# A change to a kernel

A Trainium2 kernel in raw Bass. Each change is traced through the code before it is run; then its result is given, and at the end why.

## The inputs

From the reference program:

~~~python
kernel_name = 'mk_prb_d1_jaxref_r8_5c19c8'
_drawn_inputs = setup_inputs
def setup_inputs(seed: int=0):
    np.random.seed(seed)
    _w = jnp.asarray
    def _L0_attn_setup():
        import jax, jax.numpy as jnp
        import numpy as np
        D_MODEL = 256
        N_HEADS = 16
        HEAD_DIM = D_MODEL // N_HEADS
        B, T = (2, 256)
        key = jax.random.key(seed)
        ks = jax.random.split(key, 9)
        s = 0.02
        x = jax.random.normal(ks[0], (B, T, D_MODEL), dtype=jnp.float32)
        Wq = jax.random.normal(ks[1], (N_HEADS, D_MODEL, HEAD_DIM), dtype=jnp.float32) * s
        bq = jax.random.normal(ks[2], (N_HEADS, HEAD_DIM), dtype=jnp.float32) * s
        Wk = jax.random.normal(ks[3], (N_HEADS, D_MODEL, HEAD_DIM), dtype=jnp.float32) * s
        bk = jax.random.normal(ks[4], (N_HEADS, HEAD_DIM), dtype=jnp.float32) * s
        Wv = jax.random.normal(ks[5], (N_HEADS, D_MODEL, HEAD_DIM), dtype=jnp.float32) * s
        bv = jax.random.normal(ks[6], (N_HEADS, HEAD_DIM), dtype=jnp.float32) * s
        Wo = jax.random.normal(ks[7], (D_MODEL, D_MODEL), dtype=jnp.float32) * s
        bo = jax.random.normal(ks[8], (D_MODEL,), dtype=jnp.float32) * s
        return {'x': x, 'Wq': Wq, 'bq': bq, 'Wk': Wk, 'bk': bk, 'Wv': Wv, 'bv': bv, 'Wo': Wo, 'bo': bo}
    _L0_attn_in = _L0_attn_setup()
    def _L0_ffn_setup():
        import jax, jax.numpy as jnp
        import numpy as np
        NUM_EXPERTS = 8
        TOP_K = 2
        HIDDEN = 256
        INTER = 256
        SWIGLU_LIMIT = 7.0
        BATCH, SEQ = (4, 256)
        key = jax.random.key(seed)
        k0, k1, k2, k3, k4 = jax.random.split(key, 5)
        x = jax.random.normal(k0, (BATCH, SEQ, HIDDEN), jnp.float32)
        Wr = jax.random.normal(k1, (HIDDEN, NUM_EXPERTS), jnp.float32) * 0.02
        Wg = jax.random.normal(k2, (NUM_EXPERTS, HIDDEN, INTER), jnp.float32) * 0.02
        Wu = jax.random.normal(k3, (NUM_EXPERTS, HIDDEN, INTER), jnp.float32) * 0.02
        Wd = jax.random.normal(k4, (NUM_EXPERTS, INTER, HIDDEN), jnp.float32) * 0.02
        return {'hidden_states': x, 'Wr': Wr, 'Wg': Wg, 'Wu': Wu, 'Wd': Wd}
    _L0_ffn_in = _L0_ffn_setup()
    _d = {'L0_attn_x': _L0_attn_in['x'], 'L0_attn_Wq': _L0_attn_in['Wq'], 'L0_attn_bq': _L0_attn_in['bq'], 'L0_attn_Wk': _L0_attn_in['Wk'], 'L0_attn_bk': _L0_attn_in['bk'], 'L0_attn_Wv': _L0_attn_in['Wv'], 'L0_attn_bv': _L0_attn_in['bv'], 'L0_attn_Wo': _L0_attn_in['Wo'], 'L0_attn_bo': _L0_attn_in['bo'], 'L0_ffn_Wr': _L0_ffn_in['Wr'], 'L0_ffn_Wg': _L0_ffn_in['Wg'], 'L0_ffn_Wu': _L0_ffn_in['Wu'], 'L0_ffn_Wd': _L0_ffn_in['Wd']}
    _x0 = _d['L0_attn_x']
    _d['L0_attn_x'] = jax.random.normal(jax.random.fold_in(jax.random.key(seed), 1), (2, 1024, 256), dtype=_x0.dtype)
    del _x0
    return _d
def setup_inputs(seed=0):
    import zlib
    import numpy as np
    out = dict(_drawn_inputs(seed))
    spreads = {}
    factors = {'L0_attn_Wq': 8.0,
     'L0_attn_bq': 8.0,
     'L0_attn_Wk': 8.0,
     'L0_attn_bk': 64.0,
     'L0_attn_Wv': 6.421,
     'L0_attn_bv': 8.0,
     'L0_attn_Wo': 5.035,
     'L0_attn_bo': 9.348,
     'L0_ffn_Wr': 5.46,
     'L0_ffn_Wg': 4.738,
     'L0_ffn_Wu': 4.684,
     'L0_ffn_Wd': 4.687}
    for name, (base, spread) in spreads.items():
        noise = np.random.default_rng([zlib.crc32(name.encode()), seed]).standard_normal(out[name].shape)
        drawn = base * np.exp(spread * noise) if base else spread * noise
        out[name] = jnp.asarray(drawn.astype(out[name].dtype))
    for name, factor in factors.items():
        out[name] = (out[name] * factor).astype(out[name].dtype)
    return out
~~~

## The kernel

This version passes the check below. Parts that the changes do not touch are left out, as marked.

~~~python
from contextlib import ExitStack
import concourse.bass as bass
import numpy as np
from concourse import mybir
F32 = mybir.dt.float32
BF16 = mybir.dt.bfloat16
I32 = mybir.dt.int32
U32 = mybir.dt.uint32
ALU = mybir.AluOpType
ACT = mybir.ActivationFunctionType
AX = mybir.AxisListType
P = 128
B, T, D = 2, 1024, 256
H, HD = 16, 16
E, F = 8, 256
N = B * T
NT = N // P
TB = T // P
DC = D // P
EPS = 1e-5
SCALE = HD ** -0.5
LIMIT = 7.0
NEG = -3.0e38
BANK = 512
UH = 4
# ... lines 26 to 34 stand in the diff
VROW = H * VW + 32 - VW
STEPS = [(c, j) for c in range(T // BANK) for j in range((c + 1) * BANK // P)]
NS = len(STEPS)
CHUNKS = [(h, i, s) for h in range(UH) for i in range(TB) for s in range(i * P // BANK + 1)]
# ... lines 39 to 52 stand in the diff
    t0 = max(P * j, BANK * c)
    return t0, BANK * (c + 1) - t0
def diagonal(n):
    c, j = STEPS[n]
# ... lines 57 to 69 stand in the diff
            if not starts or s - starts[-1] >= TILE_GAP:
                starts.append(s)
        done += weight[s]
# ... lines 73 to 86 stand in the diff
        if m % 3 == 2 and side:
            plan += [side.pop(0)]
    plan += side + [("negate", 0), ("neg", 0), ("load", 2), ("top",)]
    last_slot = NS * UNITS * SPS
    beside = [[] for _ in range(last_slot)]
    def at(slot, *stages):
        beside[min(slot, last_slot - 1)].extend(stages)
    at(1, ("route",))
    at(2, ("place",))
    for k in range(8):
        s = SPS * (k + 1) + 1
        at(s, ("qk_first", 8 + k))
        at(s + 1, ("qk", 8 + k))
        at(s + 2, ("qk_lo", 8 + k))
# ... lines 101 to 118 stand in the diff
            at(s, ("gather", i + 2))
        at(s + 3, ("moe_gu_first", i))
        at(s + 4, ("moe_gu", i))
# ... lines 122 to 131 stand in the diff
    chunk_at = [i * lead * SPS // NCH if i < NCH else SPS * (lead + (i - NCH) // 4) + (i - NCH) % 4
                for i in range(len(naturals))]
    chunks = [[] for _ in range(last_slot)]
    for s, stage in zip(chunk_at, naturals):
        chunks[s].append(stage)
    for g in range(NS * UNITS):
        u, n = divmod(g, NS)
        half = (u, 0) if n == 5 else (u - 1, 1) if n == 1 and u else None
        for q in range(SPS):
# ... lines 141 to 148 left out
            plan += beside[slot]
            if q == 0 and n == NS - 2 and u + 1 < UNITS:
                plan += [("neg", u + 1)]
            if q == 0 and n == 0 and u and u + 2 < UNITS:
                plan += [("load", u + 2)]
            if g and n in (4, 0) and q == UH:
# ... lines 155 to 162 stand in the diff
def bank_of(stage):
    kind = stage[0]
    if kind in ("xnt",):
        return stage[2] % 2
    if kind in ("qk", "v"):
# ... lines 168 to 174 stand in the diff
FILL_AT = {st: (bank, n) for bank in range(2) for n, st in enumerate(FILLS[bank])}
def build(nc, x_d, wqk_d, wvr_d, bqk_d, bv_d, wo_d, bo_d, wgu_d, wd_d, out_d):
    with ExitStack() as ctx:
        def sb(name, shape, dt=F32):
            return ctx.enter_context(nc.sbuf_tensor(name, shape, dt))
# ... lines 180 to 186 stand in the diff
        xnt_moe = sb("xnt", [P, DC, N])
        wqk = sb("wqk", [P, 2, DC, H * HD])
# ... lines 189 to 195 stand in the diff
        vareps = sb("vareps", [P, NT])
        rstd = sb("rstd", [P, NT])
        neghalf = sb("neghalf", [P, 4])
        stage = sb("stage", [P, 2, PARTS, T], BF16)
        resid = sb("resid", [P, 2, BANK])
        v = sb("v", [P, NT, VROW])
        packq = sb("packq", [P, SLOTS, UH, T], BF16)
        packk = sb("packk", [P, SLOTS, UH, T], BF16)
# ... lines 204 to 214 left out
        yt = sb("yt", [P, 2, DC, P])
# ... lines 216 to 224 left out
        lg = sb("lg", [P, NT, E])
        top = sb("top", [P, NT, E])
# ... lines 227 to 230 left out
        gate = sb("gate", [P, NT, 2])
# ... lines 232 to 238 left out
        place = sb("place", [P, NT, E])
# ... lines 240 to 250 left out
        token = sb("token", [P, MAX_TILES], I32)
        wgu = sb("wgu", [P, E * DC * 2 * F])
        wd = xnt_moe[:, :, :].rearrange("p c n -> p (c n)")
        xg = sb("xg", [P, 2, D])
        xgt = sb("xgt", [P, 2, DC, P])
        tanh = sb("tanh", [P, 2, F])
# ... lines 257 to 264 stand in the diff
        ps_w = ctx.enter_context(nc.psum_tensor("ps_w", [P, 2, BANK], F32))
        filled = [sem(f"filled{i}") for i in range(2)]
        freed = [sem(f"freed{i}") for i in range(2)]
        x_in = [sem(f"x_in{q}") for q in range(4)]
        wqk_in = sem("wqk_in")
        wvr_in = sem("wvr_in")
        wo_in = sem("wo_in")
# ... lines 272 to 275 left out
        first_rows = sem("first_rows")
# ... lines 277 to 280 left out
        xn_out = sem("xn_out")
        xnt_ready = sem("xnt_ready")
        qk_hi = sem("qk_hi")
        qk_mid = sem("qk_mid")
# ... lines 285 to 290 stand in the diff
        max_done = sem("max_done")
        neg_step = sem("neg_step")
        neg_cols = sem("neg_cols")
        neg_in = [sem(f"neg_in{i}") for i in range(SLOTS)]
# ... lines 295 to 300 left out
        sum_step = sem("sum_step")
        route_step = sem("route_step")
# ... lines 303 to 308 left out
        list_in = sem("list_in")
        eid_ready = sem("eid_ready")
        token_ready = sem("token_ready")
        gather_in = [sem(f"gather_in{i}") for i in range(2)]
# ... lines 313 to 319 stand in the diff
            bank, n = FILL_AT[stage]
            if n:
                pe.wait_ge(freed[bank], n)
            return bank, filled[bank]
        def wait_filled(eng, stage):
            bank, n = FILL_AT[stage]
            eng.wait_ge(filled[bank], n + 1)
            return bank
        def wait_freed(eng, stage):
            bank, n = FILL_AT[stage]
            eng.wait_ge(freed[bank], n + 1)
        def walk(stages):
# ... lines 332 to 363 stand in the diff
                    dst = packq[MAXROW + part:MAXROW + part + 1, u % SLOTS, :, :]
                    sp.dma_start(dst.rearrange("o h (i t) -> o (h i) t", t=P),
                                 negt[32 * part:32 * part + 32, :]).then_inc(neg_in[u % SLOTS], 16)
            def load_wgu(e):
                w = E * DC * 2 * F // 8
                sp.dma_start(wgu[:, w * e:w * (e + 1)], wgu_d[:, w * e:w * (e + 1)]).then_inc(wgu_in, 16)
            def load_wd(e):
                w = E * DC * D // 8
                if e == 0:
                    for k in range(QKS - 2, QKS):
                        wait_freed(sp, ("qk", k))
                    for t in range(NT - 2, NT):
                        wait_freed(sp, ("v", t))
                sp.dma_start(wd[:, w * e:w * (e + 1)], wd_d[:, w * e:w * (e + 1)]).then_inc(wd_in, 16)
            def load_list():
                sp.wait_ge(list_out, 16 * 2 * NT)
                sp.dma_start(slots[:, :], slot_d.rearrange("(p i) o -> p (i o)", p=P)).then_inc(list_in, 16)
            def load_z(t):
                if t == 0:
                    for s in range(2):
# ... lines 384 to 395 stand in the diff
                sp.dma_start(out_d[P * t:P * (t + 1), :], x[:, t, :]).then_inc(out_done, 16)
            def store_xn(q):
                sp.wait_ge(xn_ready, 4 * (q + 1))
                sp.dma_start(xn_d[P * 4 * q:P * 4 * (q + 1), :].rearrange("(t p) d -> p t d", p=P),
# ... lines 400 to 403 left out
            sp.wait_ge(consts, 1)
            sp.dma_start(slot_d.rearrange("(p c) o -> p (c o)", p=P), padv[:, :]).then_inc(list_init, 16)
            walk({"ln": store_xn, "store": store, "load": load, "neg": neg_rows, "wgu": load_wgu, "wd": load_wd,
                  "list_load": load_list, "z_load": load_z, "out": store_out})
            sp.wait_ge(out_done, 16 * NT)
        @block.gpsimd
        def _(pool):
            steps = [0]
            def chain(ins):
                ins.then_inc(const_step, 1)
                steps[0] += 1
                pool.wait_ge(const_step, steps[0])
# ... lines 416 to 444 left out
            pool.memset(packk[MAXROW:KROWS, 1:, :, :], 1.0).then_inc(consts, 1)
# ... lines 446 to 452 left out
            def gather(i):
# ... lines 454 to 456 left out
                if i >= 2:
                    wait_filled(pool, ("moe_x", i - 2))
# ... lines 459 to 466 left out
            def mask(g, h):
                u, n = divmod(g, NS)
                if h == UH - 1 and diagonal(n):
                    pool.wait_ge(probs_ready, UH * (g + 1))
                    cols = probs[:, g % 2, :, 0:P]
                    pool.affine_select(out=cols, in_=cols, compare_op=ALU.is_ge, fill=0.0, base=0,
                                       pattern=[[0, UH], [1, P]], channel_multiplier=-1).then_inc(probs_masked, 1)
            def zero_rows(u):
                if u >= SLOTS:
                    pool.wait_ge(scores_ready, UH * NS * (u - SLOTS + 1))
                    pool.wait_ge(probs_masked, DIAG[NS] * (u - 2))
                    pool.memset(packq[MAXROW:KROWS, u % SLOTS, :, :], 0.0).then_inc(maxrow_zero, 1)
                    pool.wait_ge(maxrow_zero, u - SLOTS + 1)
            walk({"list": place_tokens, "gather": gather, "scatter": scatter, "s": mask, "load": zero_rows})
        @block.scalar
        def _(act):
            def copy_xnt(q, c):
                bank = wait_filled(act, ("xnt", q, c))
                act.copy(xnt_moe[:, c, 4 * P * q:4 * P * (q + 1)], ps_w[:, bank, :]).then_inc(freed[bank], 1)
            def qk_hi_part(k):
                _, grp, op, n = qk_tile(k)
                w = k // 2
                if k == 0:
                    act.wait_ge(wqk_in, 32)
# ... lines 491 to 501 stand in the diff
            def exps(g, h):
                _, width = step_span(g % NS)
                k = UH * g + h
                act.wait_ge(scores_ready, k + 1)
# ... lines 506 to 509 left out
                act.activation(probs[:, g % 2, h, 0:width], ps_s[:, k % 3, 0:width], ACT.Exp, scale=SCALE)\
                   .then_inc(probs_ready, 1)
            def copy_y(u, c):
                act.wait_ge(pv_done, NS * u + (4 if c == 0 else NS))
                if 2 * u + c:
                    wait_filled(act, ("y_t", *divmod(2 * u + c - 1, 2)))
# ... lines 516 to 523 stand in the diff
                if i >= 2:
                    wait_filled(act, ("moe_gu", i - 2))
                act.copy(xgt[:, i % 2, :, :], ps_w[:, bank, 0:D].rearrange("p (c t) -> p c t", c=DC)).then_inc(freed[bank], 1)
            def silu_gate(i):
                bank = wait_filled(act, ("moe_gu", i))
                if i >= 2:
                    wait_freed(act, ("moe_gu", i - 2))
                act.activation(tanh[:, i % 2, :], ps_w[:, bank, 0:F], ACT.Tanh, scale=0.5).then_inc(tanh_ready, 1)
            def copy_hidt(i):
# ... lines 533 to 535 left out
                act.copy(hidt[:, i % 2, :, :], ps_w[:, bank, 0:F].rearrange("p (c t) -> p c t", c=DC)).then_inc(freed[bank], 1)
            def copy_yo(i):
                bank = wait_filled(act, ("moe_y", i))
                if i >= 2:
                    act.wait_ge(scatter_out[i % 2], 16 * (i // 2))
                act.mul(yo[:, i % 2, :], ps_w[:, bank, 0:D], 0.5).then_inc(freed[bank], 1)
# ... lines 542 to 551 stand in the diff
            count = {}
            def chain(s, ins):
                ins.then_inc(s, 1)
                count[s.name] = count.get(s.name, 0) + 1
                dve.wait_ge(s, count[s.name])
            def layernorm(q):
# ... lines 558 to 564 left out
                dve.tensor_scalar(vareps[:, span_rows(q)], mv[:, span_rows(q), 1], EPS, None, ALU.add).then_inc(var_ready, 1)
                dve.wait_ge(rstd_ready, q + 1)
                for t in range(4 * q, 4 * q + 4):
                    dve.tensor_scalar(xn[:, t, :], x[:, t, :], mv[:, t, 0:1], rstd[:, t:t + 1], ALU.subtract, ALU.mult)\
                       .then_inc(xn_ready, 1)
            def qk_resid_part(k):
                _, grp, op, n = qk_tile(k)
                bank, _ = FILL_AT[("qk", k)]
                dve.wait_ge(qk_hi, k + 1)
# ... lines 574 to 595 stand in the diff
                width = min(P * (i + 1) - BANK * s, BANK)
                into = mxa[:, u % 2, h, i:i + 1] if s == 0 else mxb[:, u % 2, h, i - TB // 2:i - TB // 2 + 1]
                if n == 0:
                    dve.wait_ge(consts, 3)
                dve.wait_ge(nat_ready, n + 1)
                if s == i * P // BANK:
# ... lines 602 to 607 left out
            def negate_max(u):
# ... lines 609 to 616 left out
                dve.tensor_tensor(negm[:, 2, :, :], negr[:, :, :], negm[:, 1, :, :], ALU.subtract).then_inc(neg_cols, 1)
            def copy_neg(u):
                bank = wait_filled(dve, ("neg", u))
                if u:
                    dve.wait_ge(neg_in[(u - 1) % SLOTS], 16 * PARTS * ((u - 1) // SLOTS + 1))
                dve.tensor_copy(negt[0:96, :], ps_w[0:96, bank, 0:P // 2].bitcast(BF16)).then_inc(freed[bank], 1)
            def normalise(u, c):
                bank = wait_filled(dve, ("y_t", u, c))
# ... lines 625 to 646 stand in the diff
                for t in range(NT - 2, NT):
                    wait_freed(dve, ("v", t))
                dve.wait_ge(consts, CONSTS)
                for t in range(NT):
                    ins = dve.max(top[:, t, :], lg[:, t, :])
                chain(route_step, ins)
                for t in range(NT):
                    ins = dve.max_index(topi[:, t, :], top[:, t, :], lg[:, t, :])
                dve.tensor_tensor(dl[:, :], top[:, :, 1], top[:, :, 0], ALU.subtract).then_inc(gate_logit, 1)
                chain(route_step, ins)
                chain(route_step, dve.tensor_copy(topf[:, :, :], topi[:, :, 0:2]))
                for k in range(2):
                    ins = dve.tensor_tensor(hot[:, k, :, :], iota8[:, :].unsqueeze(1).to_broadcast([P, NT, E]),
                                            topf[:, :, k:k + 1].to_broadcast([P, NT, E]), ALU.is_equal)
                chain(route_step, ins)
                dve.tensor_tensor(hots[:, :, :], hot[:, 0, :, :], hot[:, 1, :, :], ALU.add).then_inc(hots_ready, 1)
            def place_slots():
                wait_filled(dve, ("route",))
# ... lines 665 to 672 left out
                for k in range(2):
                    ins = dve.tensor_tensor(prod[:, k, :, :], hot[:, k, :, :], place[:, :, :], ALU.mult)
                ins.then_inc(freed[0], 1)
                wait_freed(dve, ("route",))
# ... lines 677 to 680 left out
                dve.scalar_tensor_tensor(pos[:, :, :], posrow[:, :, :], float(MAX_TILES), postile[:, :, :],
                                         ALU.mult, ALU.add).then_inc(pos_ready, 1)
                chain(route_step, dve.tensor_tensor(below[:, :, :], iota_t[:, :].unsqueeze(2).to_broadcast([P, MAX_TILES, E]),
                                                    tend[:, :].unsqueeze(1).to_broadcast([P, MAX_TILES, E]), ALU.is_ge))
                chain(route_step, dve.tensor_reduce(eidf[:, :], below[:, :, :], op=ALU.add, axis=AX.X))
                dve.tensor_scalar(eid[:, :], eidf[:, :], float(E - 1), None, ALU.min).then_inc(eid_ready, 1)
                dve.wait_ge(gate_exp, 1)
# ... lines 688 to 697 stand in the diff
                dve.tensor_scalar(token[:, :], clip[:, :], 1, None, ALU.logical_shift_right).then_inc(token_ready, 1)
            def hidden(i):
                bank, _ = FILL_AT[("moe_gu", i)]
                dve.wait_ge(tanh_ready, i + 1)
                if i >= 2:
                    wait_filled(dve, ("moe_h", i - 2))
                chain(hid_step, dve.scalar_tensor_tensor(tanh[:, i % 2, :], tanh[:, i % 2, :], 1.0, ps_w[:, bank, 0:F],
# ... lines 705 to 717 stand in the diff
            def transpose_xn(q, c):
                if q == 0 and c == 0:
                    pe.wait_ge(consts, 2)
                bank, full = wait_room(pe, ("xnt", q, c))
# ... lines 722 to 724 left out
                ins.then_inc(full, 1)
            def qk_product(k, c):
                b, grp, op, n = qk_tile(k)
                bank, _ = FILL_AT[("qk", k)]
                cols = slice(T * b + BANK * n, T * b + BANK * (n + 1))
# ... lines 730 to 740 stand in the diff
                qk_product(k, 1).then_inc(filled[FILL_AT[("qk", k)][0]], 1)
            def project_v(t):
                if t == 0:
                    pe.wait_ge(wvr_in, 32)
                if t == TB:
                    for c in range(DC):
                        wait_freed(pe, ("xnt", 3, c))
                bank, full = wait_room(pe, ("v", t))
# ... lines 749 to 751 left out
                ins.then_inc(full, 1)
            def route():
                pe.wait_ge(hots_ready, 1)
                bank, full = wait_room(pe, ("route",))
                pe.matmul(ps_w[:, bank, 0:P], lower[:, :], hots[:, :, :], start=True, stop=False, skip_group_check=True)
                for t in range(NT - 1):
                    left = NT - 1 - t
                    pe.matmul(ps_w[:, bank, E * (t + 1):P].rearrange("p (t e) -> p t e", e=E), ones[:, :],
                              hots[:, t:t + 1, :].to_broadcast([P, left, E]), start=False, stop=t == NT - 2,
                              skip_group_check=True)
                for t in range(NT):
# ... lines 763 to 775 stand in the diff
                    if u >= SLOTS:
                        pe.wait_ge(maxrow_zero, u - SLOTS + 1)
                if n >= 2:
                    pe.wait_ge(max_done, n - 1)
                pe.matmul(ps_m[:, n % 2, 0:width], packq[0:KROWS, u % SLOTS, h, P * i:P * (i + 1)],
                          packk[0:KROWS, u % SLOTS, h, BANK * s:BANK * s + width], start=True, stop=True)\
                  .then_inc(nat_ready, 1)
            def transpose_neg(u):
                pe.wait_ge(neg_cols, u + 1)
                bank, full = wait_room(pe, ("neg", u))
                pe.transpose(ps_w[0:96, bank, 0:P // 2].bitcast(BF16), negm[:, :, :, :].rearrange("p a h i -> p (a h i)"),
                             identb[:, :]).then_inc(full, 1)
            def scores(g, h):
                u, n = divmod(g, NS)
                t0, width = step_span(n)
                j = STEPS[n][1]
                k = UH * g + h
                if n == 0 and h == 0:
                    pe.wait_ge(neg_in[u % SLOTS], 16 * PARTS * (u // SLOTS + 1))
                if k >= 3:
                    pe.wait_ge(probs_ready, k - 2)
                pe.matmul(ps_s[:, k % 3, 0:width], packk[0:KROWS, u % SLOTS, h, P * j:P * (j + 1)],
                          packq[0:KROWS, u % SLOTS, h, t0:t0 + width], start=True, stop=True).then_inc(scores_ready, 1)
            def weigh_v(g):
                u, n = divmod(g, NS)
                c, j = STEPS[n]
                t0, width = step_span(n)
                b, gr = divmod(u, G)
                if g == 0:
                    pe.wait_ge(v_ready, NT)
                pe.wait_ge(probs_ready, UH * (g + 1))
                if diagonal(n):
                    pe.wait_ge(probs_masked, DIAG[NS] * u + DIAG[n + 1])
# ... lines 809 to 811 left out
                for h in range(UH):
                    at = VW * (UH * gr + h)
# ... lines 814 to 816 left out
            def transpose_y(u, c):
                pe.wait_ge(y_raw, 2 * u + c + 1)
                bank, full = wait_room(pe, ("y_t", u, c))
                for t in range(4):
# ... lines 821 to 828 stand in the diff
                ins.then_inc(full, 1)
            def project(t):
                if t == 0:
                    pe.wait_ge(wo_in, 32)
                wait_freed(pe, ("proj_t", t))
                bank, full = wait_room(pe, ("proj", t))
                for c in range(DC):
                    ins = pe.matmul(ps_w[:, bank, 0:D], yt[:, t % 2, c, :], wo[:, c, :], start=c == 0, stop=c == DC - 1)
                ins.then_inc(full, 1)
            def transpose_rows(i):
                pe.wait_ge(gather_in[i % 2], 16 * (i // 2 + 1))
                bank, full = wait_room(pe, ("moe_x", i))
                for c in range(DC):
                    ins = pe.transpose(ps_w[:, bank, P * c:P * (c + 1)], xg[:, i % 2, P * c:P * (c + 1)], ident[:, :])
                ins.then_inc(full, 1)
            def gu_product(i, c):
                bank, _ = FILL_AT[("moe_gu", i)]
# ... lines 846 to 848 left out
            def gate_up_first(i):
# ... lines 850 to 854 left out
                wait_freed(pe, ("moe_x", i))
                wait_room(pe, ("moe_gu", i))
                gu_product(i, 0)
            def gate_up(i):
                gu_product(i, 1).then_inc(filled[FILL_AT[("moe_gu", i)][0]], 1)
            def transpose_hidden(i):
                wait_freed(pe, ("moe_gu", i))
                bank, full = wait_room(pe, ("moe_h", i))
                for c in range(DC):
                    ins = pe.transpose(ps_w[:, bank, P * c:P * (c + 1)], hid[:, i % 2, P * c:P * (c + 1)], ident[:, :])
                ins.then_inc(full, 1)
            def down(i):
                wait_freed(pe, ("moe_h", i))
                bank, full = wait_room(pe, ("moe_y", i))
                for c in range(DC):
# ... lines 870 to 881 stand in the diff
    import concourse.bacc as bacc
    from concourse.bass_utils import run_bass_kernel_spmd
    a = {k: np.asarray(val) for k, val in inputs.items()}
    def chunked(w):
# ... lines 886 to 899 stand in the diff
        "wd": experts(a["L0_ffn_Wd"]),
    }
    arrays = {f"in_{k}": np.ascontiguousarray(val) for k, val in arrays.items()}
    nc = bacc.Bacc("TRN2", target_bir_lowering=False, num_devices=1)
    args = {k: nc.dram_tensor(f"in_{k}", _SHAPES[k], F32, kind="ExternalInput").ap() for k in _SHAPES}
# ... lines 905 to 909 left out
~~~

## The check

Each version is built for the chip and then run in the instruction-level simulator with its race detector on. The run must end, and the outputs must be finite and agree with the reference within bounds. A version can fail by a data race, a semaphore race, a deadlock, NaN or inf, wrong values, a read of memory that it has not written, or a refusal by the build. The simulator fills memory that was never written with NaN and refuses most reads of bytes that still belong to an earlier tile.

## Change 1, to the kernel above

~~~diff
--- before.py
+++ after.py
@@ -26,9 +26,8 @@
 G = H // UH
 UNITS = B * G
 PARTS = 3
-Q_PARTS = (0, 1, 2, 0, 1, 0)
-K_PARTS = (0, 0, 0, 1, 1, 2)
-MAXROW = HD * len(Q_PARTS)
+RUNS = ((0, 0, 0, 3), (3 * HD, 1, 0, 2), (5 * HD, 2, 0, 1))
+MAXROW = 6 * HD
 KROWS = MAXROW + PARTS
 SLOTS = 3
 VW = HD + 1
@@ -39,14 +38,16 @@
 NCH = len(CHUNKS)
 SPS = UH + 1
 NCH_COLS = sum(min(P * (i + 1) - BANK * s, BANK) for _, i, s in CHUNKS)
-STEP_COLS = 8500
+STEP_COLS = 9500
 TILE_GAP = 6
 QKS = B * 2 * (H * HD // P) * (T // BANK)
+ZS = 6
+LATE = NT - 4
 MAX_TILES = 2 * N // P + E - 1
 PAD = 4 * N
 CONSTS = 6
-LIST_FROM, LIST_TO = 3 * SPS, 12 * SPS
-EXPERTS_FROM, EXPERTS_TO = 17 * SPS, 86 * SPS
+LIST_FROM, LIST_TO = 2 * SPS, 9 * SPS
+EXPERTS_FROM, EXPERTS_TO = 11 * SPS, 84 * SPS
 SUM_FROM = EXPERTS_TO + 8
 def step_span(n):
     c, j = STEPS[n]
@@ -57,13 +58,15 @@
     return P * j >= BANK * c
 DIAG = [sum(diagonal(m) for m in range(n)) for n in range(NS + 1)]
 def qk_tile(k):
-    return k // 8, k // 4 % 2, k // 2 % 2, k % 2
-def tile_starts(taken):
+    return k // 8, k // 4 % 2, k % 2, k // 2 % 2
+def stored(k, part):
+    return part if qk_tile(k)[2] else PARTS - 1 - part
+def tile_starts():
     weight = {}
     for s in range(EXPERTS_FROM, EXPERTS_TO):
         width = step_span(s // SPS % NS)[1]
         natural = 4 * NCH_COLS // NCH if s // SPS < NS * (UNITS - 1) - 2 else 0
-        weight[s] = 0 if s in taken else max(STEP_COLS - 2 * UH * width - natural, 0)
+        weight[s] = max(STEP_COLS - 2 * UH * width - natural, 0)
     total, done, starts = sum(weight.values()), 0, []
     for s in weight:
         if done * MAX_TILES >= len(starts) * total and weight[s] and len(starts) < MAX_TILES:
@@ -73,14 +76,13 @@
     assert len(starts) == MAX_TILES, len(starts)
     return starts
 def make_plan():
-    plan = [("ln", 0), ("ln", 1)] + [("xnt", q, c) for q in range(2) for c in range(DC)]
+    plan = [("ln", 0)] + [("xnt", 0, c) for c in range(DC)] + [("ln", 1)]
     def qk(k):
         return [("qk_first", k), ("qk", k), ("qk_lo", k)]
-    for k in range(4):
-        plan += qk(k)
-    plan += [("store", 0), ("store", 1), ("load", 0), ("ln", 2)] + qk(4) + qk(5)
+    plan += qk(0) + qk(1) + [("store", 0)] + [("xnt", 1, c) for c in range(DC)] + qk(2) + qk(3)
+    plan += [("store", 1), ("load", 0), ("ln", 2)] + qk(4) + qk(5)
     plan += [("store", 2), ("ln", 3), ("v", 0), ("v", 1)] + qk(6) + qk(7) + [("store", 3), ("load", 1)]
-    plan += [("xnt", q, c) for q in range(2, 4) for c in range(DC)] + [("v", 2), ("v", 3)]
+    plan += [("xnt", q, c) for q in range(2, 4) for c in range(DC)] + [("v", 2), ("v", 3), ("bias",)]
     side = [("v", t) for t in range(4, NT)]
     for m in range(NCH):
         plan += [("nat", 0, m)]
@@ -101,18 +103,14 @@
         if k % 2:
             at(s + 3, ("store", 4 + k // 2))
     for k in range(8):
-        at(SPS * (k + 9), ("wgu", k))
-        at(SPS * (k + 9) + 3, ("wd", k))
+        at(SPS * (k + 1), ("wgu", k))
+        at(SPS * 9 + 3 + k, ("wd", k))
     for i in range(NT):
         at(LIST_FROM + i * (LIST_TO - LIST_FROM) // NT, ("list", i))
     at(LIST_TO + 2, ("list_load",))
-    at(LIST_TO + 14, ("token",))
-    at(LIST_TO + 15, ("gather", 0), ("gather", 1))
-    project_from = SPS * (G * NS + 1) + 2
-    for t in range(TB):
-        at(project_from + 2 * t, ("proj_t", t))
-        at(project_from + 2 * t + 1, ("proj", t))
-    starts = tile_starts(range(project_from - 4, project_from + 2 * TB))
+    at(LIST_TO + 6, ("token",))
+    at(LIST_TO + 7, ("gather", 0), ("gather", 1))
+    starts = tile_starts()
     for i, s in enumerate(starts):
         at(s, ("moe_x", i))
         if i + 2 < MAX_TILES:
@@ -122,10 +120,18 @@
         at(s + 5, ("moe_hid", i))
         at(s + 7, ("moe_h", i))
         at(s + 9, ("moe_y", i), ("scatter", i))
+    taken = [s + 3 for s in starts]
+    for t in range(LATE):
+        half_done = SPS * ((G * (t // TB) + G - 1) * NS + (6 if t % TB < 4 else NS + 2))
+        s = half_done + t % 4 * (3 if t >= TB else 6)
+        while s + 1 in taken:
+            s += 1
+        at(s, ("proj_t", t))
+        at(s + 1, ("proj", t))
     for t in range(NT):
         at(SUM_FROM + t * (last_slot - SUM_FROM - 12) // NT, ("z_load", t))
         at(SUM_FROM + t * (last_slot - SUM_FROM - 12) // NT + 9, ("sum", t))
-        if t < TB:
+        if t < LATE:
             at(SUM_FROM + t * (last_slot - SUM_FROM - 12) // NT + 9, ("out", t))
     naturals = [("nat", u, m) for u in range(1, UNITS) for m in range(NCH)]
     lead = NS - 2
@@ -155,8 +161,8 @@
                 plan += [("y_copy", (g - 1) // NS, 0 if n == 4 else 1)]
     last = UNITS - 1
     plan += [("pv", NS * UNITS - 1), ("y_copy", last, 1), ("y_t", last, 1), ("norm", last, 1)]
-    plan += [("proj_t", TB)]
-    for t in range(TB, NT):
+    plan += [("proj_t", LATE)]
+    for t in range(LATE, NT):
         plan += ([("proj_t", t + 1)] if t + 1 < NT else []) + [("proj", t), ("out", t)]
     return plan
 PLAN = make_plan()
@@ -168,7 +174,7 @@
         return stage[1] % 2
     if kind in ("route", "neg", "y_t", "moe_h", "moe_y", "proj_t"):
         return 0
-    if kind in ("moe_x", "moe_gu", "proj"):
+    if kind in ("bias", "moe_x", "moe_gu", "proj"):
         return 1
     return None
 FILLS = [[st for st in PLAN if bank_of(st) == bank] for bank in range(2)]
@@ -180,7 +186,7 @@
         def sem(name):
             return ctx.enter_context(nc.semaphore(name))
         xn_d = nc.dram_tensor("xn_rows", [N, D], F32).ap()
-        qk_d = nc.dram_tensor("qk_parts", [2, PARTS, H, HD, N], BF16).ap()
+        qk_d = nc.dram_tensor("qk_parts", [2, 2, PARTS, HD, H // 2, N], BF16).ap()
         slot_d = nc.dram_tensor("slot_values", [MAX_TILES * P, 1], I32).ap()
         z_d = nc.dram_tensor("expert_rows", [2 * N, D], F32).ap()
         x = sb("x", [P, NT, D])
@@ -189,7 +195,7 @@
         wvr = sb("wvr", [P, DC, H * HD + E])
         wo = sb("wo", [P, DC, D])
         bqk = sb("bqk", [P, 2, 2])
-        bv = sb("bv", [P, H * HD])
+        bv = sb("bv", [P, DC])
         bo = sb("bo", [P, D])
         stats = sb("stats", [P, NT, 6])
         mv = sb("mv", [P, NT, 2])
@@ -257,8 +263,7 @@
         hid = sb("hid", [P, 2, F])
         hidt = sb("hidt", [P, 2, DC, P])
         yo = sb("yo", [P, 2, D])
-        z = stage[:, :, :, :].rearrange("p a b t -> p (a b t)").bitcast(F32)[:, 0:2 * 2 * 2 * D // 2]
-        z = z.rearrange("p (r k d) -> p r k d", r=2, k=2)
+        z = stage[:, :, :, :].rearrange("p a b t -> p (a b t)").bitcast(F32).rearrange("p (r k d) -> p r k d", k=2, d=D)
         ps_s = ctx.enter_context(nc.psum_tensor("ps_s", [P, 3, BANK], F32))
         ps_m = ctx.enter_context(nc.psum_tensor("ps_m", [P, 2, BANK], F32))
         ps_y = ctx.enter_context(nc.psum_tensor("ps_y", [P, BANK], F32))
@@ -285,6 +290,7 @@
         qk_lo = sem("qk_lo")
         qk_out = [sem(f"qk_out{i}") for i in range(2)]
         v_ready = sem("v_ready")
+        bias_wide = sem("bias_wide")
         pack_in = [sem(f"pack_in{i}") for i in range(SLOTS)]
         maxrow_zero = sem("maxrow_zero")
         nat_ready = sem("nat_ready")
@@ -313,7 +319,7 @@
         tanh_ready = sem("tanh_ready")
         hid_step = sem("hid_step")
         scatter_out = [sem(f"scatter_out{i}") for i in range(2)]
-        z_in = [sem(f"z_in{i}") for i in range(2)]
+        z_in = [sem(f"z_in{i}") for i in range(ZS)]
         summed = sem("summed")
         out_done = sem("out_done")
         def wait_room(pe, stage):
@@ -332,32 +338,33 @@
             for kind, *args in PLAN:
                 if kind in stages:
                     stages[kind](*args)
-        PACKS = 2 * len(Q_PARTS)
+        PACKS = 2 * len(RUNS)
         def span_rows(q):
             return slice(4 * q, 4 * q + 4)
         block = ctx.enter_context(nc.Block())
         @block.sync
         def _(sp):
             def store(w):
-                b, grp, op, _ = qk_tile(2 * w)
+                b, grp, _, n = qk_tile(2 * w)
                 sp.wait_ge(qk_hi, 2 * w + 2)
                 sp.wait_ge(qk_mid, 2 * w + 2)
                 sp.wait_ge(qk_lo, 2 * w + 2)
                 for part in range(PARTS):
-                    dst = qk_d[op, part, 8 * grp:8 * grp + 8, :, T * b:T * b + T].rearrange("h d t -> (h d) t")
-                    sp.dma_start(dst, stage[:, w % 2, part, :]).then_inc(qk_out[w % 2], 16)
+                    cols = slice(T * b + BANK * n, T * b + BANK * (n + 1))
+                    sp.dma_start(qk_d[:, grp, part, :, :, cols].rearrange("o d h t -> (d h) o t"),
+                                 stage[:, w % 2, part, :].rearrange("p (o t) -> p o t", o=2)).then_inc(qk_out[w % 2], 16)
             def load(u):
                 b, g = divmod(u, G)
-                heads, cols = slice(UH * g, UH * g + UH), slice(T * b, T * b + T)
+                grp, h0 = divmod(UH * g, H // 2)
                 if u >= SLOTS:
                     sp.wait_ge(scores_ready, UH * NS * (u - SLOTS + 1))
                 for s in qk_out:
                     sp.wait_ge(s, 16 * PARTS * (2 * b + g // 2 + 1))
-                for op, (pack, parts) in enumerate(((packq, Q_PARTS), (packk, K_PARTS))):
-                    for r, part in enumerate(parts):
-                        sp.dma_start(pack[HD * r:HD * r + HD, u % SLOTS, :, :],
-                                     qk_d[op, part, heads, :, cols].rearrange("h d t -> d h t"))\
-                          .then_inc(pack_in[u % SLOTS], 16)
+                for row, *first, length in RUNS:
+                    for op, pack in enumerate((packq, packk)):
+                        src = qk_d[op, grp, first[op]:first[op] + length, :, h0:h0 + UH, T * b:T * b + T]
+                        sp.dma_start(pack[row:row + HD * length, u % SLOTS, :, :],
+                                     src.rearrange("r d h t -> (r d) h t")).then_inc(pack_in[u % SLOTS], 16)
             def neg_rows(u):
                 wait_freed(sp, ("neg", u))
                 for part in range(PARTS):
@@ -384,12 +391,12 @@
                         sp.wait_ge(scatter_out[s], 16 * len(range(s, MAX_TILES, 2)))
                     for s in qk_out:
                         sp.wait_ge(s, 16 * PARTS * QKS // 4)
-                if t >= 2:
-                    sp.wait_ge(summed, t - 1)
-                sp.dma_start(z[:, t % 2, :, :],
-                             z_d[2 * P * t:2 * P * (t + 1), :].rearrange("(p k) d -> p k d", k=2)).then_inc(z_in[t % 2], 16)
+                if t >= ZS:
+                    sp.wait_ge(summed, t - ZS + 1)
+                sp.dma_start(z[:, t % ZS, :, :],
+                             z_d[2 * P * t:2 * P * (t + 1), :].rearrange("(p k) d -> p k d", k=2)).then_inc(z_in[t % ZS], 16)
             def store_out(t):
-                if t < TB:
+                if t < LATE:
                     sp.wait_ge(summed, t + 1)
                 else:
                     wait_freed(sp, ("proj", t))
@@ -491,11 +498,19 @@
                 bank = wait_filled(act, ("qk", k))
                 if w >= 2:
                     act.wait_ge(qk_out[w % 2], 16 * PARTS * (w // 2))
-                act.activation(stage[:, w % 2, 0, BANK * n:BANK * (n + 1)], ps_w[:, bank, :], ACT.Identity,
+                act.activation(stage[:, w % 2, stored(k, 0), BANK * op:BANK * (op + 1)], ps_w[:, bank, :], ACT.Identity,
                                bias=bqk[:, op, grp:grp + 1], scale=1.0).then_inc(qk_hi, 1)
             def qk_mid_part(k):
                 wait_freed(act, ("qk", k))
-                act.copy(stage[:, k // 2 % 2, 1, BANK * (k % 2):BANK * (k % 2 + 1)], resid[:, k % 2, :]).then_inc(qk_mid, 1)
+                cols = slice(BANK * (k % 2), BANK * (k % 2 + 1))
+                act.copy(stage[:, k // 2 % 2, stored(k, 1), cols], resid[:, k % 2, :]).then_inc(qk_mid, 1)
+            def copy_v(t):
+                if t == 0:
+                    act.wait_ge(first_rows, 1)
+                bank = wait_filled(act, ("v", t))
+                dst = v[:, t, 0:H * VW].rearrange("p (h w) -> p h w", w=VW)[:, :, 0:HD]
+                act.copy(dst, ps_w[:, bank, 0:H * HD].rearrange("p (h w) -> p h w", w=HD)).then_inc(v_ready, 1)
+                act.copy(lg[:, t, :], ps_w[:, bank, H * HD:H * HD + E]).then_inc(freed[bank], 1)
             def gates():
                 act.wait_ge(gate_logit, 1)
                 act.activation(eg[:, :], dl[:, :], ACT.Exp).then_inc(gate_exp, 1)
@@ -516,8 +531,7 @@
                 act.copy(yraw[:, :], ps_y[:, :]).then_inc(y_raw, 1)
             def copy_yt(t):
                 bank = wait_filled(act, ("proj_t", t))
-                if t >= 2:
-                    wait_filled(act, ("proj", t - 2))
+                wait_filled(act, ("proj", t - 2) if t >= 2 else ("bias",))
                 act.copy(yt[:, t % 2, :, :], ps_w[:, bank, 0:D].rearrange("p (a t) -> p a t", a=DC)).then_inc(freed[bank], 1)
             def copy_xgt(i):
                 bank = wait_filled(act, ("moe_x", i))
@@ -542,10 +556,10 @@
             act.dma_start(wqk[:, :, :, :], wqk_d).then_inc(wqk_in, 16)
             act.dma_start(bqk[:, :, :], bqk_d).then_inc(wqk_in, 16)
             act.dma_start(wvr[:, :, :], wvr_d).then_inc(wvr_in, 16)
-            act.dma_start(bv[:, :], bv_d.partition_broadcast(P)).then_inc(wvr_in, 16)
+            act.dma_start(bv[:, :], bv_d).then_inc(wvr_in, 16)
             act.dma_start(wo[:, :, :], wo_d).then_inc(wo_in, 16)
             act.dma_start(bo[:, :], bo_d.partition_broadcast(P)).then_inc(wo_in, 16)
-            walk({"xnt": copy_xnt, "qk": qk_hi_part, "qk_lo": qk_mid_part, "top": gates, "s": exps, "y_copy": copy_y,
+            walk({"xnt": copy_xnt, "v": copy_v, "qk": qk_hi_part, "qk_lo": qk_mid_part, "top": gates, "s": exps, "y_copy": copy_y,
                   "proj_t": copy_yt, "moe_x": copy_xgt, "moe_gu": silu_gate, "moe_h": copy_hidt, "moe_y": copy_yo})
         @block.vector
         def _(dve):
@@ -574,22 +588,25 @@
                 if k >= 2:
                     dve.wait_ge(qk_lo, k - 1)
                 dve.scalar_tensor_tensor(resid[:, k % 2, :], ps_w[:, bank, :], bqk[:, op, grp:grp + 1],
-                                         stage[:, k // 2 % 2, 0, BANK * n:BANK * (n + 1)], ALU.add, ALU.subtract)\
+                                         stage[:, k // 2 % 2, stored(k, 0), BANK * op:BANK * (op + 1)], ALU.add, ALU.subtract)\
                    .then_inc(freed[bank], 1)
             def qk_lo_part(k):
-                w, n = divmod(k, 2)
-                cols = slice(BANK * n, BANK * (n + 1))
+                w, op = divmod(k, 2)
+                cols = slice(BANK * op, BANK * (op + 1))
                 dve.wait_ge(qk_mid, k + 1)
-                dve.tensor_tensor(stage[:, w % 2, 2, cols], resid[:, k % 2, :], stage[:, w % 2, 1, cols],
+                dve.tensor_tensor(stage[:, w % 2, stored(k, 2), cols], resid[:, k % 2, :], stage[:, w % 2, stored(k, 1), cols],
                                   ALU.subtract).then_inc(qk_lo, 1)
-            def add_v_bias(t):
-                if t == 0:
-                    dve.wait_ge(wvr_in, 32)
-                bank = wait_filled(dve, ("v", t))
-                dst = v[:, t, 0:H * VW].rearrange("p (h w) -> p h w", w=VW)[:, :, 0:HD]
-                dve.tensor_tensor(dst, ps_w[:, bank, 0:H * HD].rearrange("p (h w) -> p h w", w=HD),
-                                  bv[:, :].rearrange("p (h w) -> p h w", w=HD), ALU.add).then_inc(v_ready, 1)
-                dve.tensor_copy(lg[:, t, :], ps_w[:, bank, H * HD:H * HD + E]).then_inc(freed[bank], 1)
+            def widen_v_bias():
+                dve.wait_ge(wvr_in, 32)
+                dve.tensor_copy(yt[:, 0, :, :], bv[:, :].unsqueeze(2).to_broadcast([P, DC, P])).then_inc(bias_wide, 1)
+            def add_bias():
+                bank = wait_filled(dve, ("bias",))
+                dve.wait_ge(wo_in, 32)
+                dve.tensor_tensor(bo[:, :], ps_w[:, bank, 0:D], bo[:, :], ALU.add).then_inc(freed[bank], 1)
+                wait_freed(dve, ("bias",))
+                for t in range(NT):
+                    ins = dve.tensor_tensor(x[:, t, :], x[:, t, :], bo[:, :], ALU.add)
+                chain(route_step, ins)
             def row_max(u, m):
                 h, i, s = CHUNKS[m]
                 n = NCH * u + m
@@ -625,22 +642,22 @@
                 part = ps_w[:, bank, :].rearrange("p (t h w) -> p t h w", t=4, h=UH)
                 chain(rec_ready, dve.reciprocal(rec[:, :, :], part[:, :, :, HD]))
                 g = u % G
-                if u == G and c == 0:
-                    wait_filled(dve, ("proj_t", TB - 1))
+                if u == G:
+                    wait_filled(dve, ("proj_t", 4 * c + 3))
                 dst = y[:, 4 * c:4 * c + 4, UH * HD * g:UH * HD * (g + 1)].rearrange("p t (h w) -> p t h w", h=UH)
                 dve.tensor_tensor(dst, part[:, :, :, 0:HD], rec[:, :, :].unsqueeze(3).to_broadcast([P, 4, UH, HD]),
                                   ALU.mult).then_inc(freed[bank], 1)
             def add_experts(t):
-                dve.wait_ge(z_in[t % 2], 16 * (t // 2 + 1))
-                if t < TB:
+                dve.wait_ge(z_in[t % ZS], 16 * (t // ZS + 1))
+                if t < LATE:
                     wait_freed(dve, ("proj", t))
-                chain(sum_step, dve.scalar_tensor_tensor(x[:, t, :], z[:, t % 2, 0, :], gate[:, t, 0:1], x[:, t, :],
+                chain(sum_step, dve.scalar_tensor_tensor(x[:, t, :], z[:, t % ZS, 0, :], gate[:, t, 0:1], x[:, t, :],
                                                          ALU.mult, ALU.add))
-                dve.scalar_tensor_tensor(x[:, t, :], z[:, t % 2, 1, :], gate[:, t, 1:2], x[:, t, :],
+                dve.scalar_tensor_tensor(x[:, t, :], z[:, t % ZS, 1, :], gate[:, t, 1:2], x[:, t, :],
                                          ALU.mult, ALU.add).then_inc(summed, 1)
             def add_projection(t):
                 bank = wait_filled(dve, ("proj", t))
-                if t >= TB:
+                if t >= LATE:
                     dve.wait_ge(summed, t + 1)
                 dve.tensor_tensor(x[:, t, :], ps_w[:, bank, 0:D], x[:, t, :], ALU.add).then_inc(freed[bank], 1)
             def best_two():
@@ -688,10 +705,6 @@
                 chain(route_step, dve.tensor_scalar(dl[:, :], eg[:, :], 1.0, None, ALU.add))
                 chain(route_step, dve.reciprocal(gate[:, :, 0], dl[:, :]))
                 chain(route_step, dve.tensor_tensor(gate[:, :, 1], gate[:, :, 0], eg[:, :], ALU.mult))
-                dve.wait_ge(wo_in, 32)
-                for t in range(NT):
-                    ins = dve.tensor_tensor(x[:, t, :], x[:, t, :], bo[:, :], ALU.add)
-                chain(route_step, ins)
             def token_of_slot():
                 dve.wait_ge(list_in, 16)
                 chain(route_step, dve.tensor_scalar(clip[:, :], slots[:, :], float(2 * N - 1), None, ALU.min))
@@ -705,13 +718,16 @@
                                                          ALU.add, ALU.mult))
                 dve.scalar_tensor_tensor(hid[:, i % 2, :], tanh[:, i % 2, :], 2 * LIMIT, ps_w[:, bank, F:2 * F],
                                          ALU.min, ALU.mult).then_inc(freed[bank], 1)
-            dve.memset(v[:, :, 0:H * VW].rearrange("p t (h w) -> p t h w", w=VW)[:, :, :, HD:VW], 1.0)
-            dve.memset(v[:, :, H * VW:VROW], 1.0)
-            dve.memset(packq[MAXROW:KROWS, 0, :, :], 0.0)
-            dve.memset(packk[MAXROW:KROWS, 0, :, :], 1.0).then_inc(first_rows, 1)
-            walk({"ln": layernorm, "qk": qk_resid_part, "qk_lo": qk_lo_part, "v": add_v_bias, "nat": row_max,
+            def first_constants(w):
+                if w == 1:
+                    dve.memset(v[:, :, 0:H * VW].rearrange("p t (h w) -> p t h w", w=VW)[:, :, :, HD:VW], 1.0)
+                    dve.memset(v[:, :, H * VW:VROW], 1.0).then_inc(first_rows, 1)
+                    dve.memset(packq[MAXROW:KROWS, 0, :, :], 0.0)
+                    dve.memset(packk[MAXROW:KROWS, 0, :, :], 1.0).then_inc(first_rows, 1)
+                    widen_v_bias()
+            walk({"ln": layernorm, "qk": qk_resid_part, "qk_lo": qk_lo_part, "store": first_constants, "top": best_two, "bias": add_bias, "nat": row_max,
                   "negate": negate_max, "neg": copy_neg, "norm": normalise, "sum": add_experts, "proj": add_projection,
-                  "top": best_two, "place": place_slots, "token": token_of_slot, "moe_hid": hidden})
+                  "place": place_slots, "token": token_of_slot, "moe_hid": hidden})
         @block.tensor
         def _(pe):
             expert = {}
@@ -730,11 +746,12 @@
                 return pe.matmul(ps_w[:, bank, :], wqk[:, op, c, P * grp:P * (grp + 1)], xnt_moe[:, c, cols],
                                  start=c == 0, stop=c == DC - 1)
             def project_qk_first(k):
-                b = qk_tile(k)[0]
-                if k % 8 == 0:
+                b, grp, op, n = qk_tile(k)
+                if k == 0:
                     pe.wait_ge(wqk_in, 32)
+                if grp == op == 0:
                     for c in range(DC):
-                        wait_freed(pe, ("xnt", 2 * b + 1, c))
+                        wait_freed(pe, ("xnt", 2 * b + n, c))
                 wait_room(pe, ("qk", k))
                 qk_product(k, 0)
             def project_qk(k):
@@ -763,13 +780,20 @@
                     ins = pe.matmul(ps_w[:, bank, P:P + E], ones[:, :], hots[:, t, :], start=False, stop=t == NT - 1,
                                     skip_group_check=True)
                 ins.then_inc(full, 1)
+            def project_bias():
+                pe.wait_ge(bias_wide, 1)
+                pe.wait_ge(wo_in, 32)
+                bank, full = wait_room(pe, ("bias",))
+                for c in range(DC):
+                    ins = pe.matmul(ps_w[:, bank, 0:D], yt[:, 0, c, :], wo[:, c, :], start=c == 0, stop=c == DC - 1)
+                ins.then_inc(full, 1)
             def natural(u, m):
                 h, i, s = CHUNKS[m]
                 n = NCH * u + m
                 width = min(P * (i + 1) - BANK * s, BANK)
                 if m == 0:
                     if u == 0:
-                        pe.wait_ge(first_rows, 1)
+                        pe.wait_ge(first_rows, 2)
                     elif u == 1:
                         pe.wait_ge(consts, CONSTS)
                     pe.wait_ge(pack_in[u % SLOTS], 16 * PACKS * (u // SLOTS + 1))
@@ -821,8 +845,8 @@
                     ins = pe.transpose(ps_w[:, bank, P * t:P * (t + 1)], yraw[:, P * t:P * (t + 1)], ident[:, :])
                 ins.then_inc(full, 1)
             def transpose_heads(t):
-                if t % TB == 0:
-                    wait_freed(pe, ("y_t", G * (t // TB) + G - 1, 1))
+                if t % 4 == 0:
+                    wait_freed(pe, ("y_t", G * (t // TB) + G - 1, t // 4 % 2))
                 bank, full = wait_room(pe, ("proj_t", t))
                 for c in range(DC):
                     ins = pe.transpose(ps_w[:, bank, P * c:P * (c + 1)], y[:, t % TB, P * c:P * (c + 1)], ident[:, :])
@@ -870,12 +894,12 @@
                     ins = pe.matmul(ps_w[:, bank, 0:D], hidt[:, i % 2, c, :],
                                     wd[:, bass.ds(expert[i] * (DC * D) + c * D, D)], start=c == 0, stop=c == DC - 1)
                 ins.then_inc(full, 1)
-            walk({"xnt": transpose_xn, "qk_first": project_qk_first, "qk": project_qk, "v": project_v, "route": route, "nat": natural,
+            walk({"xnt": transpose_xn, "qk_first": project_qk_first, "qk": project_qk, "v": project_v, "route": route, "bias": project_bias, "nat": natural,
                   "neg": transpose_neg, "s": scores, "pv": weigh_v, "y_t": transpose_y, "proj_t": transpose_heads,
                   "proj": project, "moe_x": transpose_rows, "moe_gu_first": gate_up_first, "moe_gu": gate_up, "moe_h": transpose_hidden,
                   "moe_y": down})
 _SHAPES = {
-    "x": (N, D), "wqk": (P, 2, DC, H * HD), "wvr": (P, DC, H * HD + E), "bqk": (P, 2, 2), "bv": (H * HD,),
+    "x": (N, D), "wqk": (P, 2, DC, H * HD), "wvr": (P, DC, H * HD + E), "bqk": (P, 2, 2), "bv": (P, DC),
     "wo": (P, DC, D), "bo": (D,), "wgu": (P, E * DC * 2 * F), "wd": (P, E * DC * D),
 }
 def kernel(**inputs):
@@ -886,14 +910,16 @@
         return w.reshape(-1, P, w.shape[-1]).transpose(1, 0, 2)
     def heads(w):
         return w.transpose(1, 0, 2).reshape(D, H * HD)
+    def groups(w):
+        return np.moveaxis(w.reshape(2, H // 2, -1, HD), (2, 0, 3, 1), (0, 1, 2, 3)).reshape(-1, H * HD)
     def experts(w):
         return np.stack([chunked(m) for m in w], axis=1).reshape(P, -1)
     arrays = {
         "x": a["L0_attn_x"].reshape(N, D),
-        "wqk": np.stack([chunked(heads(a["L0_attn_Wq"])), chunked(heads(a["L0_attn_Wk"]))], axis=1),
+        "wqk": np.stack([chunked(groups(a["L0_attn_Wq"])), chunked(groups(a["L0_attn_Wk"]))], axis=1),
         "wvr": chunked(np.concatenate([heads(a["L0_attn_Wv"]), a["L0_ffn_Wr"]], axis=1)),
-        "bqk": np.stack([a["L0_attn_bq"].reshape(2, P).T, a["L0_attn_bk"].reshape(2, P).T], axis=1),
-        "bv": a["L0_attn_bv"].reshape(H * HD),
+        "bqk": np.stack([groups(a["L0_attn_bq"]).reshape(2, P).T, groups(a["L0_attn_bk"]).reshape(2, P).T], axis=1),
+        "bv": a["L0_attn_bv"].reshape(DC, P).T,
         "wo": chunked(a["L0_attn_Wo"]),
         "bo": a["L0_attn_bo"],
         "wgu": experts(np.concatenate([a["L0_ffn_Wg"], a["L0_ffn_Wu"]], axis=2)),
~~~

### Trace

1. The diff, in order.
- Constants: `RUNS` replaces `Q_PARTS`/`K_PARTS`; `MAXROW = 6 * HD` stays 96; `ZS = 6`, `LATE = 12`; slot windows move.
- `qk_tile` swaps op and n; `stored(k, part)` reverses part order for op 0.
- `make_plan`: first LN, xnt, qk order; new `("bias",)`; new proj placement; wgu/wd, list, token slots earlier.
- `bank_of`: bias in bank 1.
- `qk_d` becomes [2, 2, PARTS, HD, 8, N]; `bv` [P, DC]; `z` six slots over `stage`; `bias_wide`, `z_in` ×6.
- SP: `store`, `load`, `load_z`, `store_out`.
- ACT: stage indices, `copy_v`, `copy_yt` wait.
- DVE: resid/lo indices, `widen_v_bias`, `add_bias`, normalise wait, `first_constants`.
- PE: `project_qk_first`, `project_bias`, `first_rows` 2, `transpose_heads`.
- Host: `groups`, bv layout.

2. Part pairing. q stored position p holds part 2-p, as op 0 gives `PARTS - 1 - part`; k position p holds part p. `RUNS` entry (0, 0, 0, 3): q positions 0,1,2 = parts 2,1,0; k = 0,1,2. Entry (48,1,0,2): q parts 1,0; k 0,1. Entry (80,2,0,1): q part 0; k 0. Pairs: 2·0, 1·1, 0·2, 1·0, 0·1, 0·0. The old set was (0,0),(1,0),(2,0),(0,1),(1,1),(0,2). The same six. In `for row, *first, length in RUNS`, first=[q,k]. Closed.

3. Partition order. `groups` for Wq (16,256,16): reshape(2, 8, 256, 16); moveaxis of source axes 2,0,3,1 to 0..3 gives (256, 2, 16, 8), reshaped (256,256): column = grp*128 + d*8 + h. For bias (16,16): reshape (2,8,1,16) gives (1,256), then (2,128).T. `store` views DRAM `qk_d[:, grp, part, :, :, cols]` (o,d,h,t) as "(d h) o t": partition d*8+h, matching. d stride 8N and h stride N merge. `load` reads `[r, d, h0:h0+4, t]` into "(r d) h t": r stride HD*8*N, d stride 8*N, mergeable. `h0 = 4g mod 8`, grp = 4g//8. Rows d agree across q and k.

4. Store chunking. w=k//2; qk_tile(2w): b=w//4, grp=w//2%2, op 0, n=w%2. Stage columns 0:512 q, 512:1024 k, split "p (o t)" o=2. Is reuse guarded? w=2 waits `qk_out[0] >= 48`; the wait sits in `qk_hi_part` on every k of w>=2. `load(u)` waits for each parity 48*(2b + g//2 + 1): u=0 needs w=0 and w=1, which are grp 0, n 0 and 1. u=2 (g=2): w=0..3, value 96. Good. `n` in `qk_hi_part` still comes from `_, grp, op, n = qk_tile(k)`, and the stage columns use op; `w = k // 2` matches. Can two DMAs meet an earlier threshold in `qk_out`? With w=0 and w=2 on one semaphore, w=2's writes begin after 48 has been reached, so the count is clean; in `load`, multiples of 48 work similarly.

5. `store` waits `qk_hi`, `qk_mid`, `qk_lo` >= 2w+2; unchanged. In `qk_resid_part`, `_, grp, op, n` gives op for the column. resid k%2 guarded by `qk_lo >= k-1`, lo of k-2.

6. `project_qk_first`: k=0 (n=0) waits xnt q=0; the wait triggers at grp=op=0: k=0 (n 0), k=2 (n 1) per qk_tile: k=2 has op 0, n 1, grp 0, and waits q=1. k=8: q=2; k=10: q=3. Columns T*b+BANK*n are quarter 2b+n. Plan has xnt 1 before qk(2). The DVE order: ln 0, qk 0, 1, store 0, ... ln 1 precedes qk(0) in plan. PE k=0 needs xnt only. Fine. `wait_room` in the FILL order: xnt q uses bank c; FILLS follow PLAN; the "qk_first" stage is not in the fill, ("qk",k) is. Between qk_first and qk nothing occurs in the prologue.

7. V bias. Attention weights sum to one after normalisation, so bv passes through as bv @ Wo, a constant row. `widen_v_bias` broadcasts bv[:, c] to [P, DC, P] in yt slot 0; matmul: sum over c,p of bv[c*128+p]*wo[p,c,:]. Host `reshape(DC, P).T` matches `chunked(Wo)`. The output has every row the same. `add_bias` writes bo in place from PSUM plus SBUF; waits freed for its own result, then adds bo to x; the final `chain(route_step, ins)` waits for the last. x reads by LN occur earlier on DVE; xn = from x, all four ln done before bias in plan. Does anything else read x concurrently? Stores come later after `summed`. `add_projection` adds to x on DVE: for t=0, the order follows the chain. Race: `chain` counts route_step by name, so moving to earlier order keeps it consistent on DVE. Does another engine wait on route_step? Unseen lines may; earlier code had bo's chain within place_slots, so the counts in between shift by one.

8. `copy_yt(0)` writes yt slot 0 after `wait_filled("bias")`; for t=1, too. Good. Does PE `project_bias` wait on a DVE that waits on PE? DVE reaches `first_constants(1)` at plan stage ("store",1), before bias; `widen_v_bias` waits `wvr_in 32` from ACT DMAs queued at start.

9. `copy_v` moved to ACT: two ACT instructions, first increments `v_ready`, second `freed`. `freed` +1 fires on the second; ACT queue strict FIFO, though the first PSUM read's completion ordering against PE's next write rests on the engine order, as previously on DVE. `first_rows >= 1`: the first memset on v (ones columns) carries no increment, the second does; in-order completion on DVE covers. ACT writes disjoint columns of v. Who reads v? `weigh_v` waits v_ready NT; ones columns: PE saw `first_rows >= 2` in natural(0,0). lg readers: `best_two` waits `wait_freed(v NT-2, NT-1)`; earlier ones precede by bank order.

10. Wait: does ACT deadlock at `copy_v(0)`? first_rows comes at DVE stage ("store",1), before v 0 in plan. `("store", w)` appears for every w; `first_constants` acts once. `first_rows` has two increments on one engine, waits 1 and 2: in order. The memset of packq/packk in slot 0 rows 96..98 start at partition 96; load(0) DMAs write rows 0:96. Disjoint. Pool's `memset(packk[MAXROW:KROWS, 1:...])` is separate. neg_rows write packq rows 96.. after neg, whose producer follows nat.

11. On step 9: is the `freed` wait of v NT-2, NT-1 used elsewhere? `load_wd(0)` still waits last v and qk: `wd` aliases `xnt_moe`. It is at slot SPS*9+3=48. qk 15 is placed at slot SPS*8+2=42, so qk stages precede wd; v stages are all in the prologue. SP meanwhile must issue wgu at slots 5..40: `load_wgu` has no wait, so early is safe. Does SP block harmfully at wd? It waits on freed of qk 15; then store 7 at slot 44. The store at `at(s + 3, ...)` for k=7: 44, before 48. Fine.

12. `load(u)` for u=2 is in the prologue; load 3 when u=1 (q 0, n 0). Batch 1 begins at u=4, loaded at u=2. qk 8..15 finish at slot ~44 of unit 0 (NS=12, 60 slots). Unit 4's load waits qk_out 48*(2+0+1)=144: w=0,2,4. Satisfied by store 4,5 stages.

13. z: stage has 2*3*1024 bf16 = 6144 = 3072 fp32 = r × 512, r=6 = ZS. `load_z(0)` waits qk_out full 16*3*4=192 each: 8 w, four per parity, 192. QKS=16, so 16*3*16//4=192. The loop `for s in qk_out` guards the reads; stage is no longer written, as all writes precede stores. Resid reads of stage precede qk_lo, which store waits for. Good. z_in[t%6] with one DMA in flight: t waits `summed >= t-5`, i.e. t-6 summed. Good.

14. Timing positions of the tails. SUM_FROM=84*5+8=428; last_slot=480 if UNITS=8, NS=12, SPS=5. z_load stride (480-428-12)/16=2.5; sum t at 437+; t=11: 437+27=464. Late proj placement: t=11: t//8=1, t%8=3 → half_done = 5*(7*12+6)=450, s = 450+9=459 or later, proj 460+. sum(11): 428+27+9=464, and `add_experts(11)` waits freed proj 11 on DVE itself, so plan order matters: proj 11 at slot 460..461 if not taken. Starts end by 420 with s+3 near 423, so no clash: s=459, proj 460 before 464. t=8: 450/451, sum(8) at 428+20+9=457. t=9: 453/454, sum 428+22+9=459. t=10: 456/457, sum 428+25+9=462. All ordered. Yet summed counts in order: sum(t) for t<8 after proj: t=7 at half_done=5*(3*12+14)=250+18. Good. t=12..15: sum at 467..474, then add_projection in tail waits summed t+1.

15. Late heads: proj_t(8) at 450 needs y_t(7,0) and norm(7,0). half g: `half = (u,0) if n == 5` with u=7, so y_t around g=89, slots 445-449. The y_t stage is within left-out lines, but at n=5 ends before slot 450. PE waits freed of y_t, whose norm is DVE. And y for t%8 in 0..3 of batch 1 overwritten at u=4 half 0 waits `wait_filled(proj_t 3)`: proj_t 0..3 at slot 5*(36+6)=210, 216, 222, 228, later if taken. norm(4,0) at n=5 of u=4: slots 5*53=265+. Proj_t 4..7: 5*(36+14)=250, 256, 262, 268; norm(4,1) at u=5 n=1: 5*61=305. Shift of at most a few slots; fine. norm(3,1) at u=4,n=1: slots 5*49=245-249, before 250.

16. Does DVE norm(4,0) cross the new waits? `if u == G` gives 4c+3: proj_t 3 or 7 read by PE. Units 5-7 follow after. Good.

17. Bank 1 and 0 interleaving: moe_gu_first at s+3 holds bank 1 open between `gu_product(i,0)` and `gate_up` at s+4; a proj (bank 1) between them would land in the same bank. `taken = [s + 3 ...]` with `while s + 1 in taken` keeps proj out of slot s+3; at s+4 proj appended after moe_gu, as starts loop runs first. moe_x shares bank 1; at slot s. A qk_first/qk split shares bank k%2 = `stage[1] % 2`? qk ends at slot 42, tile starts from 55, lists from 10; route at slot 1 and place at 2, bank 0; qk from slot 6. FILL order handles it: qk 8+k at 6,7,8. Route's consumer is DVE at place. neg in bank 0 uses: ("neg",1) at n=10 slot 50. proj in same slot as moe_x: order in FILL handles it with freed.

18. hidden(i) holds moe_gu bank 1 until s+5 (DVE freed); proj at s+4 in plan: PE waits freed of moe_gu. ACT silu precedes. DVE executes proj's add at s+4 before moe_hid at s+5 in its walk! `add_projection(t)` at slot s+4 waits filled proj, PE's proj waits freed[1] by `hidden(i)`, which DVE reaches only at s+5. A cycle if a proj lies at slot start+4. Is a proj placed at start+4 possible? `taken` excludes only s+3. In the plan at s+4, moe_gu then proj would come. Such a proj requires proj slot ps with ps-4 a start. The exclusion therefore leaves a hole; the positions must be computed.

19. Proj slots: t=0..7: 211,217,223,229; 251,257,263,269; t=8+: 451+ (after starts). Deadlock if start in {207,213,219,225,247,253,259,265} (or shifted).

20. Weights, with widths: c=0 steps j0..3: 512,384,256,128; c=1 j0..3: 512, j4..7: 512,384,256,128. NCH_COLS per head: sum over i of 128(i+1)=4608, ×4=18432; NCH=4*(4+8)=48; natural=4*18432//48=1536. Weight=max(9500-8w-1536,0): w512: 3868; 384: 4892; 256: 5916; 128: 6940. Every slot is positive. Total per slot position: step 11 gives 6940, units 1 to 5 give 58704 each, steps 72 to 81 give 45848, and steps 82 and 83 (natural 0) give 7452 and 8476. The sum 362236 times 5 is 1811180; over 39 tiles that is 46440.5 per tile.
- Cumulative weight before slot 250 (steps 11 to 49): 5*(6940 + 3*58704 + 3868 + 4892) = 959060. Tile 21 needs 975250.8. Step 50 is n=2, weight 5916: slot 252 has 970892, slot 253 has 976808. So `starts[21] = 253`.
- Tile 20 starts at 244, so the gap is 9. Tile 22 starts at 260.

21. Tile 21: moe_gu_first at 256, moe_gu at 257, moe_hid at 258. Projection t=5: `half_done` = 5*(36+14) = 250, s = 256; 257 is not in `taken` (256 is), so `("proj", 5)` goes to slot 257, appended after `("moe_gu", 21)`. Bank 1 fill order is moe_gu 21, proj 5.
- PE: `project(5)` runs `wait_room`, needing `freed[1]` to include moe_gu 21.
- That increment comes only from `hidden(21)`, on DVE at slot 258.
- DVE at 257 stands in `add_projection(5)`, at `wait_filled(dve, ("proj", t))`, which needs PE's proj 5.

PE waits for DVE and DVE for PE. Projection 6 meets the same pattern: 263 is taken, so it moves to 264 = 260 + 4.

22. Forecast: layouts, the bias path and the z slots close. The plan order closes a PE–DVE cycle at slot 257 on every schedule, since both queues issue in program order. A hang is expected.

Verdict before the run: it deadlocks (chance of passing: 4 in 100).

### Result

The version deadlocked.

~~~text
DeadlockException: Deadlock detected!
simulate(): machine quiescent with 22 timeline(s) still parked — deadlock:
  Core 0: PE waits for ACT, ACT waits for PE.
  Core 0: PE is stuck at I-6582 (Matmult, kernel.py:860): freed1 (Sem103) is 69 and must be >= 70. ACT I-1816 (TensorCopy, kernel.py:540) would add 1, but comes 6 instructions after I-1807, where ACT is stuck; 45 more instructions would add to it.
  Core 0: AC
~~~

## Trying a fix

Step 21 found it: line 860 is `project(5)`, whose bank 1 has 70 earlier fills (21 prologue, `moe_x` and `moe_gu` 0–21, five projections). The 70th release is `hidden(21)`'s. ACT I-1816, `copy_xgt` at line 540, is merely a later adder; the message is cut.

~~~diff
--- before.py
+++ after.py
@@ -121,5 +121,5 @@
         at(s + 7, ("moe_h", i))
         at(s + 9, ("moe_y", i), ("scatter", i))
-    taken = [s + 3 for s in starts]
+    taken = [s + k for s in starts for k in (3, 4)]
     for t in range(LATE):
         half_done = SPS * ((G * (t // TB) + G - 1) * NS + (6 if t % TB < 4 else NS + 2))
~~~

Projection 5 moves to slot 258 and projection 6 to 265, each appended after its tile's `moe_hid`, so DVE runs `hidden` before `add_projection` and bank 1 is released. The other projections keep their slots. Moved `proj_t` stages still precede the overwrite of `y`. The risk is in code that the hang hid: the left-out `y_t` and `norm` slots, the six `z` slots and the late projections. Chance of passing: 82 in 100.

The patched version passed the check.

The pass confirms that keeping projections off slot s + 4 ends the hang, and that the left-out `y_t` and `norm` slots and the code after the hang hold under the check; the patched version was not run on a chip. It is a cure: the release now precedes the wait. It gives up only the chosen slots of projections 5 and 6. Reordering the stages within slot s + 4 could not serve, as `moe_hid` stands at s + 5 and `moe_gu_first`, at s + 3, holds bank 1 open. Of the 21 fills named prologue above, four, `qk` 9, 11, 13 and 15, stand at slots 12, 22, 32 and 42 and not in the prologue; the count of 70 is unchanged.

## Why change 1 failed

The rule: an engine that walks `PLAN` in order has to reach its release of a bank's previous fill before it waits for the next fill of that bank. It follows from `wait_room` and `wait_filled` counting along one fill order.

Before change 1, `weight[s] = 0 if s in taken` kept tile starts out of the projection window.

The cycle is in the semaphore waits, so a chip would hang too (not run); the Trainium skill's page on debugging hangs lists unsatisfiable waits as a cause.

The trace in hindsight. The trace's forecast of a hang was right. Step 18 decided it, by finding that DVE reaches `hidden(i)` only after `add_projection`; step 20 located tile 21 and step 21 placed projection 5. Recounted, all three hold. Step 17 left s + 4 open and step 18 corrected it. The PE and ACT pair of the message does not contradict the PE and DVE cycle, because its printed adder is only one of the 46 still to come. Step 7's remark on `route_step`, and step 15's on `y_t`, rested on left-out lines. The pass of the patched version bears out the layouts, the bias path and the `z` slots in the simulator. Step 6 says that PE's k=0 needs xnt only, but `project_qk_first` also waits for `wqk_in`, which the DMAs that ACT issues at the start raise; the forecast does not turn on it.

To carry over. When a stage is re-placed in a plan that several engines walk in order, check for each shared PSUM bank that the engine releasing the previous fill reaches that release before it waits for the new fill, over every slot the placement can choose.
